# A change to a kernel

A Trainium2 kernel in raw Bass. Each change is traced through the code before it is run; then its result is given, and at the end why.

## The inputs

The reference program's inputs, by name, type and shape:

~~~text
x: float32 [4096, 128]
adj: float32 [4096, 4096]
L0_gnn_t: float32 []
L0_gnn_alpha: float32 []
L0_gnn_beta: float32 []
L1_gnn_kernel: float32 [128, 128]
L1_gnn_bias: float32 [128]
L1_gnn_beta: float32 [4096]
L2_gnn_W: float32 [128, 128]
L2_gnn_b: float32 [128]
L3_gnn_embed: float32 [128, 128]
L3_gnn_layer: float32 [256, 128]
L3_gnn_embed_bias: float32 [128]
L3_gnn_layer_bias: float32 [128]
~~~

## The kernel

This version passes the check below. Parts that the changes do not touch are left out, as marked.

~~~python
from contextlib import ExitStack
import concourse.bass as bass
from concourse import mybir
F32, F16 = mybir.dt.float32, mybir.dt.float16
U8, U16, F8 = mybir.dt.uint8, mybir.dt.uint16, mybir.dt.float8e4
ALU, ACT = mybir.AluOpType, mybir.ActivationFunctionType
N, D = 4096, 128
P = 128
NB = N // P
NP = NB // 2
BC = 4
NCH = NB // BC
CW = BC * P
HALF = N // 2
NG = 4
GB = NB // NG
# ... lines 17 to 55 left out
def program(nc, x_in, adj, alpha, beta, l1_kernel, l1_bias, l1_beta, l2_w, l2_b, embed, layer,
            embed_bias, layer_bias, out):
    ctx = ExitStack()
    with ctx:
        def sb(name, shape, dt=F32):
            return ctx.enter_context(nc.sbuf_tensor(name, shape, dt))
# ... lines 62 to 64 left out
        adj_t = sb("adj_t", [P, NP, N], U16)
        adj_u8 = adj_t[:, :, :].bitcast(U8).rearrange("p c (i t) -> p c i t", t=2)
        adj_f8 = adj_t[:, :, :].bitcast(F8).rearrange("p c (i t) -> p c i t", t=2)
        x = sb("x", [P, NB, D])
        LO, HI = 0, 1
        h_a = sb("h_a", [P, NB, 2, D + 2], F16)
        stage = sb("stage", [P, 2, HALF])
        h_c = stage[:, :, :].rearrange("p a n -> p (a n)").bitcast(F16).rearrange(
            "p (k r f) -> p k r f", r=2, f=D)
        u_t = sb("u_t", [P, 2, N], F16)
        hw = u_t[:, :, :].rearrange("p a n -> p (a n)").bitcast(F32).rearrange(
            "p (k f) -> p k f", f=D)
        beta_t = u_t[:, :, :].rearrange("p a n -> p (a n)").rearrange(
            "p (k r i) -> p k r i", r=2, i=P)
        bytes8 = sb("bytes8", [P, 2, HALF], U8)
        hd_f = bytes8[:, :, :].bitcast(F32)
        beta_sum = bytes8[:, 1, :].bitcast(F32).rearrange("p (b i) -> p b i", i=P)
        ez = sb("ez", [P, RING, CW])
        e_parts = sb("e_parts", [P, 2, RING, CW], F16)
        agg_sb = ez[:, 0, :]
        hf = ez[:, 1, :].rearrange("p (b f) -> p b f", f=D)
        g_f = ez[:, 2:4, :].rearrange("p a (b f) -> p (a b) f", f=D)
        ep = e_parts[:, :, :, :].rearrange("p a r n -> p (a r n)")
        hs = ep[:, 0:2 * CW].rearrange("p (b r f) -> p b r f", r=2, f=D)
        v0 = ep[:, 2 * CW:6 * CW].bitcast(F32).rearrange("p (b f) -> p b f", f=D)
        act_junk = ep[:, 6 * CW:8 * CW].bitcast(F32).rearrange("p (b f) -> p b f", f=D)
        tmp = bytes8[:, 0, :].bitcast(F32).rearrange("p (b f) -> p b f", f=D)
        ht_sb = bytes8[:, 1, :].bitcast(F32)
        h0f = adj_t[:, :, (NCH - 1) * CW:].bitcast(F32).rearrange("p c (t f) -> p c t f", t=2)
        u0f = adj_t[:, :, 5 * CW:6 * CW].bitcast(F32).rearrange("p c (t f) -> p c t f", t=2)
        att_sb = sb("att_sb", [P, BC, D + 1])
        kernel_sb = sb("kernel_sb", [D, D])
        w_sb = sb("w_sb", [D, D])
        embed_top = sb("embed_top", [D, 2, D])
        layer_bot_sb = sb("layer_bot_sb", [D, D])
        layer_bot = layer_bot_sb[:, :]
        ident32_sb = sb("ident32_sb", [P, P])
        ident32 = ident32_sb[:, :]
        ident16 = sb("ident16", [P, P], F16)
# ... lines 104 to 112 stand in the diff
            cols[:, n, :] for n in range(10))
        st = sb("st", [P, GB, 6])
        mv = sb("mv", [P, BC, 2])
        mv0 = sb("mv0", [P, NB, 2])
        small = sb("small", [P, 4, BC])
        rec, ve, rs, nb = (small[:, n, :] for n in range(4))
        PB = 2 * BC
        hyp = att_sb[:, :, :].rearrange("p b f -> p (b f)")[:, 0:26 * PB].rearrange(
            "p (n b) -> p n b", b=PB)
        (n_h, l_h, v_sq, n_v, v_y, a_c, b_c, at_n, at_o, at_t, at_u, at_l, at_w, th_q, th,
         th_a, th_x, x2, a_sq, n_a, n_h2, cat_sq, n_cat, tq, h2_sq, r_a) = (
            hyp[:, n, :] for n in range(26))
        ps_s = ctx.enter_context(nc.psum_tensor("ps_s", [P, 4, CW], F32))
        ps_acc = ctx.enter_context(nc.psum_tensor("ps_acc", [P, 2, CW], F32))
        ps_t = ctx.enter_context(nc.psum_tensor("ps_t", [P, 2, CW], F32))
        score_banks = (ps_s[:, 0:2, :], ps_s[:, 2:4, :], ps_t[:, :, :])
        def bank_of(p):
            return p % 2 if p < DUO_BANKS else p % BANKS
        stage4 = stage[:, :, :].rearrange("p a (b n) -> p (a b) n", b=2)
        bytes4 = bytes8[:, :, :].rearrange("p a (b n) -> p (a b) n", b=2)
        def unit_of(n):
            return n // UPC * BC + n % BC, n % UPC // BC
        att_acc = ps_acc[:, :, :].rearrange("p k (b f) -> p (k b) f", b=2)
        w_out = ps_s[:, 0, :].rearrange("p (b f) -> p b f", f=D)
        w_out2 = ps_s[:, :, :].rearrange("p (a r) (b f) -> p a r b f", r=2, f=D)
        prep_out2 = ps_s[:, 2:4, :].rearrange("p a (b r f) -> p (a b) r f", b=2, r=2)
        names = ("params_in stored cast_done ident_ok sig_e col_ok stats_ok "
                 "rstd_ok scale_ok relu_ok hi_ok sq_ok norm_ok split0_ok u_ok ut_ps "
                 "ut_hi_ok ut_ok s_done z_done exp_done ehi_done elo_done e_used acc_free "
# ... lines 142 to 148 stand in the diff
        x_loaded = [sem(f"x_loaded{n}") for n in range(NG)]
        (params_in, stored, cast_done, ident_ok, sig_e, col_ok, stats_ok,
         rstd_ok, scale_ok, relu_ok, hi_ok, sq_ok, norm_ok, split0_ok, u_ok, ut_ps,
         ut_hi_ok, ut_ok, s_done, z_done, exp_done, ehi_done, elo_done, e_used, acc_free,
# ... lines 153 to 159 stand in the diff
        x_view = x_in.rearrange("(c p t) f -> p c t f", p=P, t=2)
        out_view = out.rearrange("(c p t) f -> p c t f", p=P, t=2)
        N_PARAMS = 12
        def parts_of(buf):
            return h_c if buf else h_a[:, :, :, 0:D]
        PAIR = slice(0, PB)
        def part_cut(pars):
            return slice(BC * pars[0], BC * (pars[-1] + 1))
        def hd_of(m):
            return hd_f[:, m % 2, :].rearrange("p (b f) -> p b f", f=D)
        def pairs(ap):
            return ap.rearrange("p (c t) f -> p c t f", t=2)
        block = ctx.enter_context(nc.Block())
        @block.sync
        def _(sp):
            for s in (w_done, l_split):
                sp.sem_inc(s, 1)
            for n in range(NG):
                sp.dma_start(x[:, GB * n:GB * (n + 1), :].rearrange("p (c t) f -> p c t f", t=2),
                             x_view[:, GB // 2 * n:GB // 2 * (n + 1), :, :]
                             ).then_inc(x_loaded[n], 16)
            def load_unit(n):
                rows, cq = unit_of(n)
                sp.dma_start(stage4[:, n % SLOTS, :],
                             adj_rows[:, rows // 2, rows % 2, cq * UNIT:(cq + 1) * UNIT]
                             ).then_inc(adj_in[n % SLOTS], 16)
            def turn_unit(n):
                rows, cq = unit_of(n)
                sp.dma_start_transpose(adj_t[:, TPU * cq:TPU * (cq + 1), P * rows:P * (rows + 1)],
                                       bytes4[:, n % SLOTS, :].bitcast(U16)
# ... lines 190 to 197 left out
            for m in range(NCH):
                sp.wait_ge(beta_split, m + 1)
                for n in range(2):
                    sp.dma_start_transpose(
# ... lines 202 to 204 left out
                        .bitcast(U16)).then_inc(beta_in, 16)
            with sp.Fori(0, NCH) as m:
# ... lines 207 to 211 left out
        def _(pool):
            g = nc.gpsimd
            g.memset(ident16[:, :], 0.0).then_inc(ident_ok, 1)
            g.memset(ident16x2[:, :], 0.0).then_inc(ident_ok, 1)
            g.memset(ident32, 0.0).then_inc(ident_ok, 1)
            pool.wait_ge(ident_ok, 3)
            for m, v in ((ident16[:, :], 1.0), (ident16x2[:, :], A_VALUE), (ident32, 1.0)):
                g.affine_select(out=m, in_=m, compare_op=ALU.not_equal, fill=v, base=0,
                                pattern=[[-1, P]], channel_multiplier=1).then_inc(ident_ok, 1)
            g.memset(neg_half, -0.5).then_inc(ident_ok, 1)
            g.memset(half, 0.5).then_inc(ident_ok, 1)
            g.memset(h_a[:, :, LO, D:D + 2], 0.0).then_inc(ident_ok, 1)
            g.memset(h_a[:, :, HI, D:D + 2], 1.0).then_inc(ident_ok, 1)
# ... lines 225 to 227 left out
            def rstd0(n):
                pool.wait_ge(stats_ok, n + 1)
                power(rs0[:, GB * n:GB * (n + 1)], neg_half).then_inc(rstd_ok, 1)
            def norm_u(n):
                pool.wait_ge(sq_ok, n + 1)
                power(norm0[:, GB * n:GB * (n + 1)], neg_half).then_inc(norm_ok, 1)
            def high_h(q):
# ... lines 235 to 237 left out
                g.tensor_copy(dst[:, :, :, HI, :], h0f[:, 2 * q:2 * q + 2]).then_inc(hi_ok, 1)
            def low_h(q):
# ... lines 240 to 242 left out
                g.tensor_tensor(dst[:, :, :, LO, :], h0f[:, 2 * q:2 * q + 2], dst[:, :, :, HI, :],
                                ALU.subtract).then_inc(split0_ok, 1)
            def high_pair(p):
# ... lines 246 to 248 left out
                for at in (2 * p % RING, 2 * p % RING + 1):
                    g.tensor_copy(e_parts[:, HI, at, :], ez[:, at, :]).then_inc(ehi_done, 1)
            def root_degree(c):
                pool.wait_ge(pow_in, 1 if c < 4 else 2 if c < 7 else 3)
                power(dis[:, BC * c:BC * (c + 1)], neg_half).then_inc(pow_ok, 1)
# ... lines 254 to 270 left out
            low_h(5)
            norm_u(2)
            high_h(6)
            low_h(6)
            high_pair(0)
            high_h(7)
            low_h(7)
            high_pair(1)
            norm_u(3)
            for p in range(2, 9):
                high_pair(p)
            for c in range(NCH):
                for k in range(9 if c == 0 else 0, NP):
                    high_pair(NP * c + k)
                    if (c, k) in ROOT_AT:
                        root_degree(ROOT_AT[c, k])
            pool.wait_ge(pow_in, 4)
            power(d2, neg_half).then_inc(pow_ok, 1)
            def rstd(at):
                pool.wait_ge(l_stats, at + 1)
                power(ve, neg_half).then_inc(l_rstd, 1)
            def root(src, dst, ready, done, count):
                pool.wait_ge(ready, count)
                g.tensor_tensor(dst, src, half.broadcast_to(dst.shape), ALU.pow).then_inc(done, 1)
            def of_chunk(cols, par):
                return cols[:, BC * par:BC * (par + 1)]
            with pool.Fori(0, NCH) as m:
                rstd(m)
                pool.wait_ge(l_relu, m + 1)
# ... lines 300 to 307 stand in the diff
                root(of_chunk(v_sq, par), of_chunk(n_v, par), v_sq_in, n_v_ok, at + 1)
            def roots_of_pair(i):
# ... lines 310 to 321 stand in the diff
                    root_h(2 * i + 2 + par, par)
            roots_of_pair(NCH // 2 - 1)
            def roots_of_part(i, pars, k):
                for par in pars:
                    root(of_chunk(a_sq, par), of_chunk(n_a, par), a_sq_in, n_a_ok,
                         2 * i + par + 1)
                cut = part_cut(pars)
                root(cat_sq[:, cut], n_cat[:, cut], cat_sq_in, n_cat_ok, k + 1)
                for par in pars:
                    root_v(NCH + 2 * i + par, par)
            with pool.Fori(0, NCH // 2 - 2) as i:
                roots_of_part(i, (0, 1), i)
            for n in range(4):
                roots_of_part(NCH // 2 - 2 + n // 2, (n % 2,), NCH // 2 - 2 + n)
        @block.scalar
        def _(act):
            a = nc.scalar
            one = lambda v: v.rearrange("(a n) -> a n", a=1).broadcast_to([P, v.shape[0]])
            for dst, src in ((alpha_c, one(alpha)), (beta_c, one(beta)),
                             (kernel_sb[:, :], l1_kernel), (w_sb[:, :], l2_w),
                             (embed_top[:, 0, :], embed), (embed_top[:, 1, :], layer[0:D, :]),
                             (layer_bot, layer[D:2 * D, :]),
                             (l1_bias_bc, one(l1_bias)), (l2_b_bc, one(l2_b)),
                             (eb_bc, one(embed_bias)), (lb_bc, one(layer_bias))):
                act.dma_start(dst, src).then_inc(params_in, 16)
            act.dma_start(l1b.rearrange("p (c t) -> p c t", t=2),
                          l1_beta.rearrange("(c p t) -> p c t", p=P, t=2)).then_inc(params_in, 16)
            def cast_unit(n):
                rows, cq = unit_of(n)
# ... lines 351 to 353 left out
                a.activation(bytes4[:, n % SLOTS, :], stage4[:, n % SLOTS, :], ACT.Copy,
                             scale=A_BYTE, accum_out=deg_parts[:, rows, cq:cq + 1]
                             ).then_inc(cast_done, 1)
            def relu_quarter(q):
                if q % 2 == 0:
                    act.wait_ge(scale_ok, q + 2)
                for k in range(BC * q, BC * (q + 1)):
                    last = a.activation(h0f[:, k // 2, k % 2, :], x[:, k, :], ACT.Relu,
                                        bias=nb0[:, k:k + 1], scale=rs0[:, k:k + 1])
                last.then_inc(relu_ok, 1)
            def put_ut(q):
                act.wait_ge(ut_ps, q + 1)
                a.activation(u_t[:, HI, CW * q:CW * (q + 1)], ps_t[:, q % 2, :], ACT.Copy
# ... lines 367 to 374 left out
            def high_hd(m):
# ... lines 376 to 382 left out
                a.activation(h_c[:, BC * m:BC * (m + 1), HI, :], hd, ACT.Copy
# ... lines 384 to 444 left out
            def agg_evac(at, bank):
                act.wait_ge(agg_done, at + 1)
# ... lines 447 to 449 left out
            def relu_chunk(m, at):
                act.wait_ge(l_scale, at + 1)
                act.wait_ge(l_split, at + 1)
                for b in range(BC):
                    last = a.activation(hf[:, b, :], x[:, ds(BC * m + b, 1), :]
                                        .rearrange("p a f -> p (a f)"), ACT.Relu,
                                        bias=nb[:, b:b + 1], scale=rs[:, b:b + 1])
                last.then_inc(l_relu, 1)
# ... lines 458 to 468 left out
            with act.Fori(0, NCH // 2 - 1) as i:
                for par in range(2):
                    layer0_chunk(2 * i + 2 + par, ps_acc[:, par, :])
            with act.Fori(0, NCH // 2) as i:
                for par in range(2):
                    relu_chunk(2 * i + par, NCH + 2 * i + par)
            def squares(src, dst, scale=1.0, ready=None, count=0):
                act.drain()
                if ready is not None:
                    act.wait_ge(ready, count)
                for b in range(BC):
                    last = a.activation(act_junk[:, b, :], src(b), ACT.Square, scale=scale,
                                        accum_out=dst(b))
                return last
# ... lines 483 to 485 left out
            def prep_evac(m, par):
                act.wait_ge(prep_done, m + 1)
                a.activation(v0[:, BC * par:BC * (par + 1), :], prep_out2[:, :, 0, :], ACT.Copy
                             ).then_inc(v_out, 1)
# ... lines 490 to 493 left out
            def ln_step(k, cut=PAIR):
                act.wait_ge(ln_in, k)
                a.activation(at_l[:, cut], at_u[:, cut], ACT.Ln).then_inc(ln_out, 1)
            def tanh_step(k, src, cut=PAIR):
                act.wait_ge(tanh_in, k)
                a.activation(th[:, cut], src, ACT.Tanh).then_inc(tanh_out, 1)
            def squares_h2(i):
                for par in range(2):
                    squares(lambda b: g_f[:, BC * par + b, :],
                            lambda b: h2_sq[:, BC * par + b:BC * par + b + 1],
                            ready=h2_ok, count=2 * i + par + 1
# ... lines 505 to 513 left out
            with act.Fori(0, NCH // 2 - 1) as i:
                m = 2 * i + 2
                ht_evac(m - 1)
                ln_step(2 * i + 1)
                prep_evac(m - 1, 1)
                tanh_step(i + 1, n_v)
                agg_evac(2 * NCH + m, ps_acc[:, 0, :])
                squares_h2(i)
                ln_step(2 * i + 2)
                agg_evac(2 * NCH + m + 1, ps_acc[:, 1, :])
                relu_chunk(m, 2 * NCH + m)
                squares_h(m)
                ht_evac(m)
                relu_chunk(m + 1, 2 * NCH + m + 1)
                squares_h(m + 1)
                prep_evac(m, 0)
            i = NCH // 2 - 1
            ht_evac(NCH - 1)
            ln_step(2 * i + 1)
            prep_evac(NCH - 1, 1)
            tanh_step(i + 1, n_v)
            squares_h2(i)
            ln_step(2 * i + 2)
            def layer3_part(i, pars, k):
                banks = (ps_acc[:, 0, :], ps_acc[:, 1, :], ps_t[:, 1, :], ps_t[:, 0, :])
                for par in pars:
                    agg_evac(3 * NCH + 2 * i + par, banks[(2 * i + par) % 4])
                    squares(lambda b: w_out2[:, par, 1, b, :],
                            lambda b: a_sq[:, BC * par + b:BC * par + b + 1],
                            ready=agg_turned, count=2 * i + par + 1
# ... lines 544 to 549 stand in the diff
                            ready=v_ok, count=2 * i + par + 1
                            ).then_inc(v_sq_in, 1)
                ln_step(NCH + k + 1, cut)
                tanh_step(NCH // 2 + 2 * k + 2, n_v[:, cut], cut)
            for i in range(NCH // 2 - 2):
                layer3_part(i, (0, 1), i)
            for n in range(4):
                layer3_part(NCH // 2 - 2 + n // 2, (n % 2,), NCH // 2 - 2 + n)
        @block.vector
        def _(dve):
            v = nc.vector
            def stats0(n):
                dve.wait_ge(x_loaded[n], 16)
                for k in range(GB):
                    v.bn_stats(st[:, k, :], x[:, GB * n + k, :])
                dve.drain()
                for k in range(GB):
                    v.bn_aggr(mv0[:, GB * n + k, :], st[:, k, :])
                dve.drain()
                v.tensor_scalar(rs0[:, GB * n:GB * (n + 1)], mv0[:, GB * n:GB * (n + 1), 1],
                                LN_EPS, None, ALU.add).then_inc(stats_ok, 1)
            def scale0(n):
                g = slice(GB * n, GB * (n + 1))
                dve.wait_ge(rstd_ok, n + 1)
                v.scalar_tensor_tensor(nb0[:, g], mv0[:, g, 0], -H_SCALE, rs0[:, g], ALU.mult,
                                       ALU.mult).then_inc(scale_ok, 1)
                v.tensor_scalar(rs0[:, g], rs0[:, g], H_SCALE, None, ALU.mult
                                ).then_inc(scale_ok, 1)
            def square_h(q):
                dve.wait_ge(relu_ok, q + 1)
                for b in range(BC):
                    k = BC * q + b
                    h = h0f[:, k // 2, k % 2, :]
                    v.scalar_tensor_tensor(u0f[:, k // 2, k % 2, :], h,
                                           1.0 / (H_SCALE * H_SCALE), h, ALU.mult,
                                           ALU.mult, accum_out=sq_h[:, k:k + 1])
# ... lines 586 to 596 left out
            def low_ut(q):
                dve.wait_ge(ut_hi_ok, q + 1)
                cols_q = slice(CW * q, CW * (q + 1))
                v.tensor_tensor(u_t[:, LO, cols_q], ps_t[:, q % 2, :], u_t[:, HI, cols_q],
                                ALU.subtract).then_inc(ut_ok, 1)
            def x_minus_h(c, blocks):
                v.scalar_tensor_tensor(pairs(x[:, blocks, :]), h0f[:, c, :, :], x_coef,
                                       pairs(x[:, blocks, :]), ALU.mult, ALU.add
                                       ).then_inc(x_less, 1)
            def beta_columns():
# ... lines 607 to 611 left out
                v.tensor_scalar(shift_c, shift_c, E_SHIFT, None, ALU.add).then_inc(col_ok, 1)
            def gate_columns():
                dve.wait_ge(sig_e, 1)
                v.tensor_scalar(sig_c, e_alpha, 1.0, None, ALU.add)
# ... lines 616 to 619 left out
                v.tensor_scalar(x_coef, sig_c, 1.0, -1.0 / H_SCALE, ALU.add, ALU.mult)
# ... lines 621 to 630 left out
            def low_pair(p):
                for g_s in (2 * p, 2 * p + 1):
                    dve.wait_ge(ehi_done, g_s + 1)
                    v.tensor_tensor(e_parts[:, LO, g_s % RING, :], ez[:, g_s % RING, :],
                                    e_parts[:, HI, g_s % RING, :], ALU.subtract
                                    ).then_inc(elo_done, 1)
            def att_evac(c):
                dve.wait_ge(e_used, NB * (c + 1))
# ... lines 639 to 643 left out
            def att_tail(c, b):
# ... lines 645 to 648 left out
                v.scalar_tensor_tensor(xb, att_sb[:, b, 0:D], rec[:, b:b + 1], xb,
                                       ALU.mult, ALU.add).then_inc(x_att, 1)
            def degrees(first, end):
                cut = slice(BC * first, BC * end)
                dve.wait_ge(cast_done, UPC * end)
                v.tensor_reduce(deg[:, cut], deg_parts[:, cut, :], mybir.AxisListType.X,
                                ALU.add)
# ... lines 656 to 658 left out
            def sum_hd(m):
# ... lines 660 to 665 left out
                v.tensor_tensor(hd_of(m), hm[:, :, HI, :], hm[:, :, LO, :], ALU.add
                                ).then_inc(hd_sum, 1)
            def low_hd(m):
                dve.wait_ge(hd_hi, m + 1)
                dst = h_c[:, BC * m:BC * (m + 1), :, :]
                v.tensor_tensor(dst[:, :, LO, :], hd_of(m), dst[:, :, HI, :], ALU.subtract
# ... lines 672 to 727 left out
            x_minus_h(slice(NP - 2, NP), slice(NB - BC, NB))
# ... lines 729 to 758 left out
            for n, (y, y2) in enumerate(((eb_bc, y2_embed), (lb_bc, y2_layer))):
                v.scalar_tensor_tensor(g_f[:, n, :], y, 1.0, y, ALU.mult, ALU.mult, accum_out=y2)
            v.tensor_scalar(beta2, l1b, B_SCALE / H_SCALE, None, ALU.mult)
            dve.drain()
            v.tensor_scalar(d2, deg, 1.0 / A_BYTE, 1.0, ALU.mult, ALU.add).then_inc(pow_in, 1)
            v.scalar_tensor_tensor(inv_deg, deg, 1.0 / A_BYTE, l1b, ALU.mult, ALU.add)
# ... lines 765 to 769 left out
            def update_x(col, src, m):
                for b in range(BC):
                    xb = x[:, ds(BC * m + b, 1), :].rearrange("p a f -> p (a f)")
                    v.scalar_tensor_tensor(xb, src[:, b, :], col[:, ds(BC * m + b, 1)], xb,
                                           ALU.mult, ALU.add)
                dve.drain()
            def norm_stats(m):
# ... lines 777 to 783 left out
                v.tensor_scalar(ve, mv[:, :, 1], LN_EPS, None, ALU.add).then_inc(l_stats, 1)
            def norm_scale(L, m):
                dve.wait_ge(l_rstd, NCH * L + m + 1)
                if L == 1:
# ... lines 788 to 794 left out
            def split(dst, src, done):
                v.tensor_copy(dst[:, :, HI, :], src)
                dve.drain()
                v.tensor_tensor(dst[:, :, LO, :], src, dst[:, :, HI, :], ALU.subtract
                                ).then_inc(done, 1)
            def split_h(L, m):
                dve.wait_ge(l_relu, NCH * L + m + 1)
                split(hs if L == 2 else parts_of(L % 2)[:, ds(BC * m, BC), :, :], hf, l_split)
            dve.wait_ge(pow_ok, NCH + 1)
            h_a0 = parts_of(0)
            def layer0_step(m, first=False):
# ... lines 806 to 811 left out
                v.tensor_copy(hm[:, :, HI, :], hf)
                v.tensor_tensor(tmp, hf, beta2[:, ds(BC * m, BC)].unsqueeze(2)
                                .broadcast_to([P, BC, D]), ALU.mult)
                dve.drain()
                v.tensor_tensor(hm[:, :, LO, :], hf, hm[:, :, HI, :], ALU.subtract
                                ).then_inc(l_split, 1)
                if not first:
                    dve.wait_ge(beta_in, 32 * m)
                split(hs, tmp, beta_split)
            layer0_step(0, True)
            with dve.Fori(0, NCH - 1) as i:
                layer0_step(i + 1)
            def beta_add(m, bank):
                kb = ds(BC * m, BC)
                v.tensor_tensor(beta_sum, beta_t[:, kb, HI, :], beta_t[:, kb, LO, :], ALU.add)
                dve.drain()
                dve.wait_ge(agg_done, NCH + m + 1)
                v.scalar_tensor_tensor(agg_sb, bank, B_SCALE / (H_SCALE * A_VALUE),
                                       beta_sum.rearrange("p b i -> p (b i)"), ALU.mult, ALU.add
                                       ).then_inc(agg_out, 1)
            def layer1_step(m, par):
                beta_add(m, ps_acc[:, par, :])
                dve.wait_ge(w_done, NCH + m + 2)
                dve.wait_ge(bias_in, m + 1)
                update_x(inv_deg, w_out, m)
                norm_stats(m)
                norm_scale(1, m)
                split_h(1, m)
            dve.wait_ge(beta_in, 32 * NCH)
# ... lines 841 to 847 stand in the diff
                v.tensor_scalar(at_o[:, cut], at_n[:, cut], -1.0, 1.0, ALU.mult, ALU.add)
                dve.drain()
                v.reciprocal(at_o[:, cut], at_o[:, cut])
                dve.drain()
                v.scalar_tensor_tensor(at_t[:, cut], at_n[:, cut], 2.0, at_o[:, cut], ALU.mult,
# ... lines 853 to 877 stand in the diff
                dve.wait_ge(n_v_ok, at + pars[-1] + 1)
                v.tensor_tensor(n_v[:, cut], n_v[:, cut], scale[:, cut], ALU.mult)
                dve.drain()
                v.tensor_scalar(n_v[:, cut], n_v[:, cut], EPS, None, ALU.max).then_inc(tanh_in, 1)
                dve.drain()
                v.reciprocal(th_q[:, cut], n_v[:, cut])
# ... lines 884 to 902 stand in the diff
                                       ALU.mult)
                v.tensor_scalar(x2[:, cut], x2[:, cut], -1.0, 1.0, ALU.mult, ALU.add)
                dve.drain()
                v.tensor_scalar(b_c[:, cut], b_c[:, cut], EPS, None, ALU.max)
                dve.drain()
                v.reciprocal(b_c[:, cut], b_c[:, cut])
                dve.drain()
                v.tensor_tensor(a_c[:, cut], th_q[:, cut], b_c[:, cut], ALU.mult)
                v.tensor_tensor(b_c[:, cut], b_c[:, cut], x2[:, cut], ALU.mult)
                dve.drain()
            def layer2_x(m):
                dve.wait_ge(w_done, 2 * NCH + m + 2)
                for b in range(BC):
                    v.scalar_tensor_tensor(tmp[:, b, :], w_out[:, b, :],
                                           d2[:, ds(BC * m + b, 1)], l2_b_bc, ALU.mult, ALU.add)
                dve.drain()
                xc = x[:, ds(BC * m, BC), :]
                v.scalar_tensor_tensor(xc, tmp, 0.0, xc, ALU.max, ALU.add)
                dve.drain()
                norm_stats(m)
            def embed_begin(i):
                dve.wait_ge(n_h_ok, 2 * i + 2)
                atanh_begin(n_h, 1.0)
                atanh_end(l_h, 2 * i + 1)
                dot_with(eb_bc, v_out, 2 * i)
                exp_map_add(l_h, y2_embed, 2 * i, i + 1)
                for b in range(PB):
                    v.tensor_scalar(g_f[:, b, :], eb_bc, b_c[:, b:b + 1], None, ALU.mult)
                dve.drain()
                for b in range(PB):
                    last = v.scalar_tensor_tensor(g_f[:, b, :], v0[:, b, :], a_c[:, b:b + 1],
                                                  g_f[:, b, :], ALU.mult, ALU.add)
                    if b % BC == BC - 1:
                        last.then_inc(h2_ok, 1)
            def log_begin(i):
                dve.wait_ge(n_h2_ok, 2 * i + 2)
                atanh_begin(n_h2, H_SCALE)
            def log_end(i, par):
                cut = slice(BC * par, BC * (par + 1))
                v.tensor_tensor(g_f[:, cut, :], g_f[:, cut, :], l_h[:, cut].unsqueeze(2)
                                .broadcast_to([P, BC, D]), ALU.mult)
                dve.drain()
                split(parts_of(0)[:, ds(BC * (2 * i + par), BC), :, :], g_f[:, cut, :], split_g)
            for m in range(2):
                layer2_x(m)
                norm_scale(2, m)
                split_h(2, m)
            with dve.Fori(0, NCH // 2 - 1) as i:
                m = 2 * i + 2
                embed_begin(i)
                layer2_x(m)
                log_begin(i)
                norm_scale(2, m)
                atanh_end(l_h, 2 * i + 2)
                split_h(2, m)
                layer2_x(m + 1)
                log_end(i, 0)
                norm_scale(2, m + 1)
                log_end(i, 1)
                split_h(2, m + 1)
            embed_begin(NCH // 2 - 1)
            log_begin(NCH // 2 - 1)
            atanh_end(l_h, NCH)
            log_end(NCH // 2 - 1, 0)
            log_end(NCH // 2 - 1, 1)
            def layer3_part(i, pars, k):
                cut = part_cut(pars)
                blocks = range(BC * pars[0], BC * (pars[-1] + 1))
                dve.wait_ge(n_a_ok, 2 * i + pars[-1] + 1)
                v.tensor_scalar(n_a[:, cut], n_a[:, cut], EPS, None, ALU.max
                                ).then_inc(tanh_in, 1)
# ... lines 974 to 988 stand in the diff
                                ).then_inc(cat_sq_in, 1)
                dve.wait_ge(w_done, 3 * NCH + 2 * i + pars[-1] + 2)
                for b in blocks:
                    last = v.scalar_tensor_tensor(v0[:, b, :], w_out2[:, b // BC, 0, b % BC, :],
                                                  tq[:, b:b + 1],
                                                  hw[:, ds(PB * i + b, 1), :]
                                                  .rearrange("p a f -> p (a f)"),
                                                  ALU.mult, ALU.add)
                    if b % BC == BC - 1:
# ... lines 998 to 1005 stand in the diff
                    for b in range(BC * par, BC * (par + 1)):
                        xb = x[:, ds(PB * i + b, 1), :].rearrange("p a f -> p (a f)")
                        v.scalar_tensor_tensor(xb, lb_bc, b_c[:, b:b + 1], xb, ALU.mult, ALU.add)
                    dve.drain()
                    for b in range(BC * par, BC * (par + 1)):
                        xb = x[:, ds(PB * i + b, 1), :].rearrange("p a f -> p (a f)")
                        last = v.scalar_tensor_tensor(xb, v0[:, b, :], a_c[:, b:b + 1], xb,
                                                      ALU.mult, ALU.add)
                    last.then_inc(x_done, 1)
            with dve.Fori(0, NCH // 2 - 2) as i:
                layer3_part(i, (0, 1), i)
            for n in range(4):
                layer3_part(NCH // 2 - 2 + n // 2, (n % 2,), NCH // 2 - 2 + n)
        @block.tensor
        def _(pe):
            t = nc.tensor
            pe.wait_ge(ident_ok, 10)
            def turn_u(q):
                pe.wait_ge(u_ok, q + 1)
                if q >= 2:
                    pe.wait_ge(ut_ok, q - 1)
                for k in range(BC * q, BC * (q + 1)):
                    last = t.transpose(ps_t[:, q % 2, P * (k % BC):P * (k % BC + 1)],
                                       u0f[:, k // 2, k % 2, :], ident32)
                last.then_inc(ut_ps, 1)
            def scores(p):
                c = p // NP
                before = [o for o in range(max(0, p - BANKS), p) if bank_of(o) == bank_of(p)]
                if before:
# ... lines 1035 to 1037 left out
                for k in (2 * (p % NP), 2 * (p % NP) + 1):
                    for n, (rj, ri) in enumerate(((HI, HI), (HI, LO), (LO, HI))):
                        last = t.matmul(score_banks[bank_of(p)][:, k % 2, :],
# ... lines 1041 to 1043 left out
                last.then_inc(s_done, 1)
            def att_products(g_s):
                c, s = g_s // NB, g_s % NB
# ... lines 1047 to 1051 left out
                for b in range(BC):
                    for n, (re, rh) in enumerate(((HI, HI), (HI, LO), (LO, HI))):
                        last = t.matmul(att_acc[:, b, 0:D + 1],
# ... lines 1055 to 1057 left out
                                        stop=(s == NB - 1 and n == 2),
                                        skip_group_check=True)
                last.then_inc(e_used, 1)
# ... lines 1061 to 1083 left out
            att_pair(5)
            turn_u(7)
            scores(8)
            att_pair(6)
            scores(9)
            for p in range(7, NP * (NCH - 1)):
                scores(p + BANKS)
                att_pair(p)
            def aggregate(L, c, q):
                h = parts_of((L + 1) % 2)
                if L == 0 and c < 2:
                    acc = ps_t[:, c, :]
                elif L == 3 and c % 4 >= 2:
                    acc = ps_t[:, 3 - c % 4, :]
                else:
                    acc = ps_acc[:, c % 2, :]
                if q == 0:
                    if L == 3 and c >= 2:
                        if c >= 4:
                            pe.wait_ge(agg_out, NCH * L + c - 3)
                        elif c == 3:
                            pe.wait_ge(ht_out, NCH)
                    elif L == 0 and c < 2:
                        pe.wait_ge(exp_done, PAIRS - 2)
                        for at in adj_turned:
                            pe.wait_ge(at, 16 * UPC // SLOTS * NCH)
                    elif L == 0 and c < 4:
                        pe.wait_ge(acc_free, 2 * NCH)
                    else:
                        pe.wait_ge(agg_out, NCH * L + c - 1)
# ... lines 1114 to 1125 stand in the diff
                                        adj_f8[:, k // 2, CW * c:CW * (c + 1), k % 2],
                                        start=(k == 0 and r == LO),
                                        stop=(k == NB - 1 and r == HI))
                if q == NB // BC - 1:
                    last.then_inc(agg_done, 1)
            for p in range(NP * (NCH - 1), PAIRS):
                if p + BANKS < PAIRS:
                    scores(p + BANKS)
                for g_s in (2 * p, 2 * p + 1):
                    att_products(g_s)
                    if g_s % NB in FILL_AT:
                        aggregate(0, *QUARTERS_0[FILL_AT.index(g_s % NB)])
            pe.wait_ge(params_in, 16 * N_PARAMS)
            def weights(L, m):
                at = NCH * L + m
                pe.wait_ge(agg_out, at + 1)
                if L < 3:
                    if at:
                        pe.wait_ge(l_stats, at)
                    for b in range(BC):
                        block_t = agg_sb[:, P * b:P * (b + 1)]
                        if L == 0:
                            last = t.transpose(w_out[:, b, :], block_t, ident32)
                        else:
                            last = t.matmul(w_out[:, b, :], block_t,
                                            (kernel_sb, w_sb)[L - 1][:, :], start=True, stop=True)
                else:
                    if m == 0:
                        pe.wait_ge(l_stats, 3 * NCH)
                    elif m == 1:
                        pe.wait_ge(hw_out, NCH)
                    else:
                        pe.wait_ge(v_ok, m - 1)
                    for b in range(BC):
                        last = t.transpose(w_out2[:, m % 2, 1, b, :],
                                           agg_sb[:, P * b:P * (b + 1)], ident32)
                    last.then_inc(agg_turned, 1)
                    for b in range(BC):
                        last = t.matmul(w_out2[:, m % 2, 0, b, :], agg_sb[:, P * b:P * (b + 1)],
                                        layer_bot, start=True, stop=True)
                last.then_inc(w_done, 1)
            def turn_h(L, m):
                pe.wait_ge(l_split, NCH * L + m + 2)
                for b in range(BC):
                    for r in (LO, HI):
                        last = t.matmul(ps_t[:, 0, P * b:P * (b + 1)], hs[:, b, r, :], ident16[:, :],
                                        start=(r == LO), stop=(r == HI))
                last.then_inc(ht_ps, 1)
            def prepare(L, m):
                pe.wait_ge(ht_out, m + 1)
                for b in range(BC):
                    last = t.matmul(prep_out2[:, b, :, :], ht_sb[:, P * b:P * (b + 1)],
                                    embed_top[:, :, :], start=True, stop=True)
                last.then_inc(prep_done, 1)
            def small_steps(L, idx):
                for steps, after in ((weights, W_AFTER), (turn_h, T_AFTER), (prepare, V_AFTER)):
                    for m, at in enumerate(after[L]):
                        if at == idx:
                            steps(L, m)
            for L in range(4):
                quarters = (QUARTERS_0, QUARTERS, QUARTERS, QUARTERS_3)[L]
                for idx, (c, q) in enumerate(quarters):
                    if L or idx >= len(FILL_AT):
                        aggregate(L, c, q)
                    if L:
                        small_steps(L - 1, idx + len(quarters))
                    small_steps(L, idx)
# ... lines 1193 to 1212 left out
~~~

## The check

Each version is built for the chip and then run in the instruction-level simulator with its race detector on. The run must end, and the outputs must be finite and agree with the reference within bounds. A version can fail by a data race, a semaphore race, a deadlock, NaN or inf, wrong values, a read of memory that it has not written, or a refusal by the build. The simulator fills memory that was never written with NaN and refuses most reads of bytes that still belong to an earlier tile.

## Change 1, to the kernel above

~~~diff
--- before.py
+++ after.py
@@ -104,9 +104,9 @@
         ident16x2 = sb("ident16x2", [P, P], F16)
         bias_bc = sb("bias_bc", [P, 4, D])
         l1_bias_bc, l2_b_bc, eb_bc, lb_bc = (bias_bc[:, n, :] for n in range(4))
-        scal = sb("scal", [P, 12])
+        scal = sb("scal", [P, 13])
         (alpha_c, beta_c, e_alpha, sig_c, sig_h, x_coef, beta_s, shift_c, y2_embed, y2_layer,
-         neg_half, half) = (scal[:, n:n + 1] for n in range(12))
+         neg_half, half, ln_first) = (scal[:, n:n + 1] for n in range(13))
         deg_parts = sb("deg_parts", [P, NB, 4])
         cols = sb("cols", [P, 10, NB])
         (deg, dis, inv_deg, beta2, d2, l1b, rs0, nb0, sq_h, norm0) = (
@@ -142,7 +142,7 @@
                  "pow_in pow_ok hd_sum hd_hi hd_ok agg_done agg_out agg_turned w_done l_stats "
                  "l_rstd l_scale l_relu l_split ht_ps ht_out prep_done bias_in hw_out x_done "
                  "h_sq_in n_h_ok v_sq_in n_v_ok h2_sq_in n_h2_ok a_sq_in n_a_ok cat_sq_in "
-                 "n_cat_ok tanh_in tanh_out ln_in ln_out h2_ok v_ok v_out split_g beta_split beta_in "
+                 "n_cat_ok tanh_in tanh_out ln_in ln_out h2_ok v_ok v_out split_g loop_in loop_out beta_split beta_in "
                  "x_less x_att").split()
         adj_in = [sem(f"adj_in{n}") for n in range(SLOTS)]
         adj_turned = [sem(f"adj_turned{n}") for n in range(SLOTS)]
@@ -153,7 +153,8 @@
          pow_in, pow_ok, hd_sum, hd_hi, hd_ok, agg_done, agg_out, agg_turned, w_done, l_stats,
          l_rstd, l_scale, l_relu, l_split, ht_ps, ht_out, prep_done, bias_in, hw_out, x_done,
          h_sq_in, n_h_ok, v_sq_in, n_v_ok, h2_sq_in, n_h2_ok, a_sq_in, n_a_ok, cat_sq_in,
-         n_cat_ok, tanh_in, tanh_out, ln_in, ln_out, h2_ok, v_ok, v_out, split_g, beta_split,
+         n_cat_ok, tanh_in, tanh_out, ln_in, ln_out, h2_ok, v_ok, v_out, split_g, loop_in, loop_out,
+         beta_split,
          beta_in, x_less, x_att) = (
             sem(n) for n in names)
         adj_rows = adj.rearrange("(c p t) n -> p c t n", p=P, t=2)
@@ -300,8 +301,16 @@
                 g.tensor_tensor(x[:, ds(BC * m, BC), :], x[:, ds(BC * m, BC), :],
                                 l1_bias_bc.unsqueeze(1).broadcast_to([P, BC, D]), ALU.add
                                 ).then_inc(bias_in, 1)
-            with pool.Fori(0, NCH) as m:
+            def self_loops(m, op, done):
+                for b in range(BC):
+                    k = BC * m + b
+                    own = adj_f8[:, k // 2, P * k:P * (k + 1), k % 2]
+                    last = g.tensor_tensor(own, own, ident16x2[:, :], op, saturate=False)
+                last.then_inc(done, 1)
+            for m in range(NCH):
                 rstd(NCH + m)
+                pool.wait_ge(agg_done, NCH + m + 1)
+                self_loops(m, ALU.add, loop_in)
             def root_h(m, par):
                 root(sq_h[:, ds(BC * m, BC)], of_chunk(n_h, par), h_sq_in, n_h_ok, m + 1)
             def root_v(at, par):
@@ -310,12 +319,15 @@
                 for par in (0, 1):
                     root_v(2 * i + par, par)
                 for par in (0, 1):
+                    pool.wait_ge(agg_done, 2 * NCH + 2 * i + par + 1)
+                    self_loops(2 * i + par, ALU.subtract, loop_out)
+                for par in (0, 1):
                     root(of_chunk(h2_sq, par), of_chunk(n_h2, par), h2_sq_in, n_h2_ok,
                          2 * i + par + 1)
             for m in (0, 1):
                 rstd(2 * NCH + m)
                 root_h(m, m)
-            with pool.Fori(0, NCH // 2 - 1) as i:
+            for i in range(NCH // 2 - 1):
                 roots_of_pair(i)
                 for par in (0, 1):
                     rstd(2 * NCH + 2 * i + 2 + par)
@@ -544,6 +556,7 @@
                             ).then_inc(a_sq_in, 1)
                 cut = part_cut(pars)
                 tanh_step(NCH // 2 + 2 * k + 1, n_a[:, cut], cut)
+                a.activation(ln_first, half, ACT.Ln)
                 for par in pars:
                     squares(lambda b: v0[:, BC * par + b, :],
                             lambda b: v_sq[:, BC * par + b:BC * par + b + 1],
@@ -841,7 +854,7 @@
             with dve.Fori(0, NCH // 2) as i:
                 for par in range(2):
                     layer1_step(2 * i + par, par)
-            def atanh_begin(n, factor, cut=PAIR):
+            def atanh_begin(n, factor, cut=PAIR, between=lambda step: None):
                 v.tensor_scalar(at_n[:, cut], n[:, cut], EPS, MAX_TANH, ALU.max, ALU.min)
                 v.tensor_scalar(n[:, cut], n[:, cut], EPS, None, ALU.max)
                 dve.drain()
@@ -853,25 +866,31 @@
                                        ALU.mult)
                 dve.drain()
                 v.tensor_scalar(at_u[:, cut], at_t[:, cut], 1.0, None, ALU.add).then_inc(ln_in, 1)
+                between(0)
                 dve.drain()
                 v.scalar_tensor_tensor(at_w[:, cut], at_u[:, cut], -1.0, n[:, cut], ALU.add,
                                        ALU.mult)
+                between(1)
                 dve.drain()
                 v.reciprocal(at_w[:, cut], at_w[:, cut])
+                between(2)
                 dve.drain()
                 v.scalar_tensor_tensor(at_w[:, cut], at_t[:, cut], 0.5 * factor, at_w[:, cut],
                                        ALU.mult, ALU.mult)
+                between(3)
                 dve.drain()
             def atanh_end(dst, k, cut=PAIR):
                 dve.wait_ge(ln_out, k)
                 v.tensor_tensor(dst[:, cut], at_l[:, cut], at_w[:, cut], ALU.mult)
                 dve.drain()
-            def dot_with(y, ready, count, pars=(0, 1)):
-                for par in pars:
+            def dot(y, b, spare):
+                v.scalar_tensor_tensor(spare, v0[:, b, :], 1.0, y, ALU.mult, ALU.mult,
+                                       accum_out=v_y[:, b:b + 1])
+            def dot_with(y, ready, count):
+                for par in (0, 1):
                     dve.wait_ge(ready, count + par + 1)
                     for b in range(BC * par, BC * (par + 1)):
-                        v.scalar_tensor_tensor(tmp[:, b % BC, :], v0[:, b, :], 1.0, y,
-                                               ALU.mult, ALU.mult, accum_out=v_y[:, b:b + 1])
+                        dot(y, b, tmp[:, b % BC, :])
                     dve.drain()
             def exp_map_add(scale, y2, at, k_tanh, pars=(0, 1)):
                 cut = part_cut(pars)
@@ -884,19 +903,15 @@
                 dve.drain()
                 v.tensor_tensor(th_q[:, cut], th_q[:, cut], scale[:, cut], ALU.mult)
                 dve.drain()
+                dve.wait_ge(tanh_out, k_tanh)
+                v.tensor_tensor(th_q[:, cut], th_q[:, cut], th[:, cut], ALU.mult)
+                dve.drain()
                 v.scalar_tensor_tensor(th_a[:, cut], v_y[:, cut], 2.0, th_q[:, cut], ALU.mult,
                                        ALU.mult)
                 v.tensor_tensor(th_x[:, cut], v_sq[:, cut], th_q[:, cut], ALU.mult)
                 dve.drain()
-                v.tensor_tensor(th_x[:, cut], th_x[:, cut], th_q[:, cut], ALU.mult)
-                dve.drain()
-                dve.wait_ge(tanh_out, k_tanh)
-                v.tensor_tensor(th_q[:, cut], th_q[:, cut], th[:, cut], ALU.mult)
-                v.tensor_tensor(th_a[:, cut], th_a[:, cut], th[:, cut], ALU.mult)
-                v.tensor_tensor(th_x[:, cut], th_x[:, cut], th[:, cut], ALU.mult)
-                dve.drain()
-                v.tensor_tensor(x2[:, cut], th_x[:, cut], th[:, cut], ALU.mult)
                 v.tensor_scalar(a_c[:, cut], th_a[:, cut], 1.0, None, ALU.add)
+                v.tensor_tensor(x2[:, cut], th_x[:, cut], th_q[:, cut], ALU.mult)
                 dve.drain()
                 v.scalar_tensor_tensor(b_c[:, cut], x2[:, cut], y2, a_c[:, cut], ALU.mult, ALU.add)
                 v.scalar_tensor_tensor(th_q[:, cut], a_c[:, cut], y2, th_q[:, cut], ALU.add,
@@ -974,15 +989,12 @@
                 dve.drain()
                 v.reciprocal(r_a[:, cut], n_a[:, cut])
                 dve.drain()
-                v.tensor_tensor(cat_sq[:, cut], r_a[:, cut], r_a[:, cut], ALU.mult)
-                dve.drain()
-                v.tensor_tensor(cat_sq[:, cut], cat_sq[:, cut], a_sq[:, cut], ALU.mult)
-                dve.drain()
                 dve.wait_ge(tanh_out, NCH // 2 + 2 * k + 1)
                 v.tensor_tensor(tq[:, cut], th[:, cut], r_a[:, cut], ALU.mult)
-                v.tensor_tensor(cat_sq[:, cut], cat_sq[:, cut], th[:, cut], ALU.mult)
-                dve.drain()
-                v.tensor_tensor(cat_sq[:, cut], cat_sq[:, cut], th[:, cut], ALU.mult)
+                dve.drain()
+                v.tensor_tensor(cat_sq[:, cut], tq[:, cut], a_sq[:, cut], ALU.mult)
+                dve.drain()
+                v.tensor_tensor(cat_sq[:, cut], cat_sq[:, cut], tq[:, cut], ALU.mult)
                 dve.drain()
                 v.tensor_tensor(cat_sq[:, cut], cat_sq[:, cut],
                                 sq_h[:, ds(PB * i + cut.start, len(blocks))], ALU.add
@@ -998,8 +1010,11 @@
                         last.then_inc(v_ok, 1)
                 dve.drain()
                 dve.wait_ge(n_cat_ok, k + 1)
-                atanh_begin(n_cat, 1.0, cut)
-                dot_with(lb_bc, v_ok, 2 * i, pars)
+                dve.wait_ge(v_ok, 2 * i + pars[-1] + 1)
+                def dots(step):
+                    for par in pars:
+                        dot(lb_bc, BC * par + step, g_f[:, BC * par + step, :])
+                atanh_begin(n_cat, 1.0, cut, dots)
                 atanh_end(l_h, NCH + k + 1, cut)
                 exp_map_add(l_h, y2_layer, NCH + 2 * i, NCH // 2 + 2 * k + 2, pars)
                 for par in pars:
@@ -1114,12 +1129,8 @@
                 if c < (4 if L == 3 else 2):
                     ready, n = ((hd_ok, 0), (l_split, 1), (l_split, NCH + 1), (split_g, 0))[L]
                     pe.wait_ge(ready, n + q + 1)
-                if L == 2 and q == NB // BC - 1:
-                    for b in range(BC):
-                        for r in (LO, HI):
-                            t.matmul(acc[:, P * b:P * (b + 1)], h[:, BC * c + b, r, :],
-                                     ident16x2[:, :], start=False, stop=False,
-                                     skip_group_check=True)
+                if L >= 2 and q == c:
+                    pe.wait_ge((loop_in, loop_out)[L - 2], c + 1)
                 for k in range(BC * q, BC * (q + 1)):
                     for r in (LO, HI):
                         last = t.matmul(acc, h[:, k, r, :],
~~~

### Trace

1. Diff, hunk by hunk:
- `scal` grows to 13 columns, and `ln_first` is column 12.
- Semaphores `loop_in` and `loop_out` join `names` and the tuple.
- Pool gets `self_loops`, an in-place fp8 update of `adj_f8` diagonal blocks. It adds after layer 1 and subtracts inside `roots_of_pair`. Two Pool loops become Python loops.
- ScalarE gets an Ln of `half` into `ln_first` in `layer3_part`.
- VectorE: `atanh_begin` takes `between`, and `dot` is split out. `exp_map_add` is reordered, `cat_sq` is computed through `tq`, and layer 3 dots go to `g_f`.
- PE: the `ident16x2` matmuls of L == 2 go, and a wait at `q == c` for L >= 2 comes.

2. Names and space. `names` has "split_g loop_in loop_out beta_split beta_in", and the tuple has the same order, so no semaphore is shifted. Bytes per partition: adj_t 131072, x 16384, h_a 16640, stage 16384, u_t 16384, bytes8 4096. With RING 4 (views reach 8*CW of `ep` and row 3 of `ez`), ez and e_parts are 8192 each. That is 217344. att_sb 2064, four 512-byte matrices 2048, embed_top 1024, two identities 512, bias 2048 and the small tensors 2384 with scal at 48 give 227424. Against the 229376 active bytes there are 1952 left, from which the DMA scratch still comes off, and the growth is 4. Lines 62 to 64 are not shown.

3. Does the diagonal lie where the removed matmuls put it? The old term added `h[:, BC*c+b]` times `ident16x2` to `acc[:, P*b:P*(b+1)]`. The main matmul for k = BC*c+b reads `adj_f8[:, k//2, CW*c:CW*(c+1), k%2]`. Its columns P*b.. of the chunk are P*k.. overall. `own` is `adj_f8[:, k // 2, P * k:P * (k + 1), k % 2]`. For m=0, b=0: pair 0, columns 0:128, t=0. For m=3, b=1: k=13, pair 6, columns 1664:1792, t=1, inside chunk 3 (1536:2048). For m=7, b=3: k=31, pair 15, columns 3968:4096, t=1. All agree.

4. Is the fp8 value exact? Entries are 0 or A_VALUE if the adjacency is binary. The sum is A_VALUE or twice that, a step of one exponent, and subtraction restores it. The constants are in left-out lines. Off-diagonal entries meet 0.0. The operands are SBUF, fp8 with a 2-byte step and fp16, with no PSUM. GpSimd may read both, and a 1-byte element may start anywhere. Whether the builder takes `saturate=False` here is not printed, and the Trainium skill does not say.

5. Does the add race layer 1 reads? Pool waits `agg_done, NCH + m + 1`. PE increments it on the last matmul of q=7, and the Trainium skill's TensorE page says matmuls complete in program order. For m=0 the count is 9, for m=7 it is 16. Other chunks occupy other columns. Reads of the same chunk in layer 2 with q != c touch other pairs, since BC is even and pairs never straddle quarters. The read with q == c waits `loop_in, c + 1`: 1, 4, 8 for c = 0, 3, 7. `last.then_inc` marks only b=3. Is that enough for the first three? The GPSIMD page of the Trainium skill has each core working in order on its own 16 partitions, and the instruction completes only when all eight are done. So every core has finished its shares of b=0..2 before b=3 completes. That closes it.

6. Does the subtract race layer 2? It waits `agg_done, 2*NCH + 2*i + par + 1`: 17 and 18 for i=0, 23 and 24 for i=3. Layer 3 reads q == c after `loop_out, c + 1`. The subtract reads what the add wrote; between them are `loop_in`, PE's wait on it, and PE's `agg_done`. That is a semaphore chain, and both touch the same partitions per core. `ident16x2` was completed before PE's `ident_ok, 10`, which precedes any `agg_done`.

7. Can Pool stall in a cycle? `rstd(NCH+m)` already waits `l_stats` NCH+m+1, incremented after VectorE's `beta_add` waited `agg_done` NCH+m+1, so the new wait is already met. In `roots_of_pair(i)`, `root_v` needs `v_sq_in` 2i+2, which comes from embed data of chunk 2i+1, behind its layer 2 aggregation. PE needs `loop_in` m+1 only at q == m. For c < 2, `l_split` NCH+1+q+1 already demands layer 1 chunk q. For c >= 2, chunk 0's q=7 has already asked for layer 1 chunk 7. In layer 3, `n_h2_ok` comes after the subtract in Pool order, so `split_g` q+1 implies `loop_out` q+1. No cycle appears; the QUARTERS tables are left out.

8. Unrolled loops. Pool `root_h(2*i+2+par, par)` runs m = 2..7, then `roots_of_pair(3)` closes, so the trip counts are unchanged. `rstd` runs 18..23 after 16 and 17.

9. `a.activation(ln_first, half, ACT.Ln)`: `half` is written once under `ident_ok` and ordered through PE and `ut_ps` to ScalarE. Ln of 0.5 is finite. Two writes of `ln_first` are separated by `act.drain()` in `squares`. The following Square writes `act_junk`, a different tensor.

10. The dots. `dot_with` used to wait `v_ok` per par; now `dve.wait_ge(v_ok, 2 * i + pars[-1] + 1)` stands ahead. With pars (0,1) that is 2i+2, and with (1,) also 2i+2. A `dve.drain()` sits between the v0 writes and this code. `between` runs steps 0..3, so b = 0..3 and 4..7: every `v_y` column. `between(3)` is followed by a drain before `exp_map_add` reads `v_y`. The scratch `g_f[:, b, :]` overlays ez rows 2 and 3. Its last ScalarE reader is `squares_h2(3)`, behind `n_h2_ok` 8, which `log_begin(3)` waited for. `agg_sb` and `hf` are rows 0 and 1. Could PE or the DMA queues touch it in layer 3? The printed users do not.

11. Inside `atanh_begin`, no dot reads at_u, at_w or at_t, and each original dependent pair still has its drain. The embed call passes the no-op lambda.

12. `exp_map_add`: th_q becomes q*th first. Then th_a = 2*v_y*q*th, th_x = v_sq*q*th, and x2 = th_x*th_q = v_sq*(q*th)^2. The old x2 was v_sq*q*q*th*th. Every read-after-write has a drain between. `a_c` and `x2` are independent, and the drain before `b_c` remains. The `tanh_out` wait moves up, but `tanh_in` was incremented before it. `th` is last read before the next `tanh_in`.

13. `cat_sq`: the old value was r*r*a_sq*th*th. The new one is tq*a_sq*tq with tq = th*r, with drains after tq and after each product. `a_sq` is covered by `n_a_ok`. `tq` is still complete before the v0 step.

14. PE group: removing matmuls with start=False and stop=False leaves `start=(k == 0 and r == LO)` and the stop at k=31 intact.

15. Weighing. No race, cycle or arithmetic change was found. The riskiest access is Pool's in-place write of `adj_f8` between layers, closed by `agg_done` on one side and `pe.wait_ge((loop_in, loop_out)[L - 2], c + 1)` on the other. The residual risk is a build refusal of the fp8 operation, or unseen constants. The forecast is a pass.

Verdict before the run: it passes the check (chance of passing: 84 in 100).

### Result

The version passed the check. It also gave the right result on a Trainium2 chip.

## Why change 1 passed

A near version failed with a data race:

~~~text
RaceCondition: Single-core race (core 0)
WRITE(bytes8) without proper synchronization with prior op WRITE(bytes8) which is DVE instruction #1345, but this WRITE is only synchronized with DVE instructions through #1343.
Prior Instruction I-5088 : DVE TensorScalarPtr out=[dt.float32@bytes8_set:[[1024, 128], [1, 128]], dt.float32@att_sb_set+32:[[516, 128], [1, 1]]] in=[dt.float32@e_parts_set+512:[[2048, 128], [1, 128]], 1, dt.float32@bias_bc_set+384:[[512, 128], [1, 128]]] op0=AluOpType.mult reverse0=False op1=AluOpType.mult reverse1=False apply_transpose=False is_tensor_scalar_addr=False is_scalar_tensor_tensor=True is_tensor_tensor_scan=False negate_second_output=False 
[cut]
~~~

From that version to this one:

~~~diff
--- before.py
+++ after.py
@@ -884,6 +884,6 @@
                 v.tensor_tensor(dst[:, cut], at_l[:, cut], at_w[:, cut], ALU.mult)
                 dve.drain()
-            def dot(y, b):
-                v.scalar_tensor_tensor(tmp[:, b % BC, :], v0[:, b, :], 1.0, y, ALU.mult, ALU.mult,
+            def dot(y, b, spare):
+                v.scalar_tensor_tensor(spare, v0[:, b, :], 1.0, y, ALU.mult, ALU.mult,
                                        accum_out=v_y[:, b:b + 1])
             def dot_with(y, ready, count):
@@ -891,5 +891,5 @@
                     dve.wait_ge(ready, count + par + 1)
                     for b in range(BC * par, BC * (par + 1)):
-                        dot(y, b)
+                        dot(y, b, tmp[:, b % BC, :])
                     dve.drain()
             def exp_map_add(scale, y2, at, k_tanh, pars=(0, 1)):
@@ -1014,5 +1014,5 @@
                 def dots(step):
                     for par in pars:
-                        dot(lb_bc, BC * par + step)
+                        dot(lb_bc, BC * par + step, g_f[:, BC * par + step, :])
                 atanh_begin(n_cat, 1.0, cut, dots)
                 atanh_end(l_h, NCH + k + 1, cut)
~~~

The easiest place to break is the dots threaded between the steps of `atanh_begin`. With `pars` (0, 1), `dots(step)` issues two dots back to back with no drain between them, one for block `step` and one for block 4 + `step`.

The near version sent both to `tmp[:, b % BC, :]`, so blocks 0 and 4 shared slot 0. The message's prior instruction is the par 0 dot of step 0. It writes bytes8 at offset 0, its accumulator is att_sb+32 (column 0 of `v_y`, slice 4 of width 8), it reads e_parts+512 (`v0` block 0), and its other operand is bias_bc+384 (`lb_bc`). The second write is cut, so it is likely the par 1 dot, block 4. The message says that write is synchronized only through DVE #1343, not #1345.

The passing version gives each dot its own block, `g_f[:, BC * par + step, :]`. The two outputs and the two `v_y` columns are therefore disjoint, and the `dve.drain()` after each `between` orders one step from the next. `dot_with` keeps `tmp`, but it handles one par at a time: four different slots, then a drain.

The deciding rule is the message's: two DVE writes to the same bytes need synchronization even on one engine. That agrees with the Trainium skill's VectorE page, which says the pipeline flush is not a data-visibility fence.

The trace in hindsight. Step 10 came nearest: it named the scratch `g_f[:, b, :]` and cleared it against its earlier users. It did not ask whether the two adjacent dots of one step overlap each other, which is the fault that the near version shows. Step 11 tested the dots only against reads of at_u, at_w and at_t. The closing step ranked the Pool update of `adj_f8` as riskiest; its `agg_done` and `loop_in`/`loop_out` reasoning stands on recount. Step 4 rested on an assumed binary adjacency, left-out constants and an open `saturate=False`, and step 7 on unseen QUARTERS tables. The result settles that the build accepts the fp8 operation, that no deadlock occurs, and that values agree for this test's inputs, on the chip too.

To carry over. When work is interleaved into the gaps of another VectorE sequence, check that instructions now falling between the same two drains write different scratch bytes, including scratch that nobody reads and slots chosen by a modulo such as `b % BC`.
